# A change to a kernel

A Trainium2 kernel in raw Bass. Each change is traced through the code before it is run; then its result is given, and at the end why.

## The inputs

The reference program's inputs, by name, type and shape:

~~~text
x: float32 [6250, 256]
src: int32 [100000]
dst: int32 [100000]
edge_attr_8: float32 [100000, 8]
edge_type_8: int32 [100000]
L0_gnn_Wq: float32 [256, 256]
L0_gnn_Wk: float32 [256, 256]
L0_gnn_Wv: float32 [256, 256]
L0_gnn_Wo: float32 [256, 256]
L0_ffn_W1: float32 [256, 1024]
L0_ffn_b1: float32 [1024]
L0_ffn_Wg: float32 [1024, 8]
L0_ffn_bg: float32 [8]
L0_ffn_Wd: float32 [8, 1024, 256]
L0_ffn_bd: float32 [8, 256]
L1_gnn_W: float32 [8, 256, 256]
L1_gnn_attn_src: float32 [8, 32]
L1_gnn_attn_dst: float32 [8, 32]
L1_ffn_router_w: float32 [8, 256]
L1_ffn_w1: float32 [8, 256, 256]
L1_ffn_b1: float32 [8, 256]
L1_ffn_w2: float32 [8, 256, 256]
L1_ffn_b2: float32 [8, 256]
~~~

## The kernel

This version passes the check below. Parts that the changes do not touch are left out, as marked.

~~~python
from contextlib import ExitStack
import concourse.bass as bass
from concourse import mybir
ALU = mybir.AluOpType
ACT = mybir.ActivationFunctionType
AX = mybir.AxisListType
F32 = mybir.dt.float32
BF16 = mybir.dt.bfloat16
I32 = mybir.dt.int32
U32 = mybir.dt.uint32
P = 128
N, FEAT, HEADS = 6250, 256, 8
DH = FEAT // HEADS
E = 100000
RELS = 8
EXPERTS = 8
HID = 1024
BLOCKS = 50
# ... lines 19 to 23 left out
IT = 16
CHUNKS = 16
STEPS = -(-(TILES + LAST_BLOCK) // IT) * IT
ITS = STEPS // IT
SPAD = STEPS + IT
CS = SPAD // CHUNKS
SGROUPS = -(-SPAD // P)
# ... lines 31 to 35 left out
PACK = 64
# ... lines 37 to 45 left out
def end_phase(nc, m):
    nc.clear_and_free_semaphores(m.phase_sems)
    m.phase_sems = []
    nc.all_engine_barrier()
def sems(nc, m, prefix, names):
    return {n: new_sem(nc, m, f"{prefix}_{n}") for n in names.split()}
def hold(eng, m):
    eng.sem_inc(m.passed, 1)
class Link:
    def __init__(self, eng, sem):
        self.eng, self.sem, self.n = eng, sem, 0
    def __call__(self, ins):
        self.n += 1
        ins.then_inc(self.sem, 1)
        self.eng.wait_ge(self.sem, self.n)
# ... lines 61 to 66 left out
        block = ctx.enter_context(nc.Block())
        @block.gpsimd
        def _(pool):
            link = Link(pool, s["pool"])
            link(pool.memset(m.ident[:, :], 0.0))
            link(pool.affine_select(out=m.ident[:, :], in_=m.ident[:, :], compare_op=ALU.not_equal, fill=1.0,
                                    base=0, pattern=[[-1, 128]], channel_multiplier=1))
            pool.iota(tmp[:, :], pattern=[[1, 128]], base=0, channel_multiplier=0).then_inc(s["raw"], 1)
            pool.iota(hm[:, :], pattern=[[128, 2], [-DH, 8]], base=0, channel_multiplier=1).then_inc(s["raw"], 1)
            pool.memset(m.e_const[:, :], 2.718281828459045)
            pool.memset(m.mhalf[:, :], -0.5)
            link(pool.memset(m.ones_row[:, :], 1.0))
# ... lines 79 to 89 left out
def merge_path(nc, m, d):
    with ExitStack() as ctx:
        s = sems(nc, m, "path", "load pool link rows psb jt jtc jout g0 g1 g2 gt gc sent end")
        sb = lambda n, sh, dt: ctx.enter_context(nc.sbuf_tensor(f"path_{n}", sh, dt))
# ... lines 94 to 107 left out
        sent = sb("sent", [1, 2], I32)
# ... lines 109 to 116 left out
        block = path.enter_context(nc.Block())
# ... lines 118 to 137 left out
        def _(pool):
            pool.iota(tile_i[:, :], pattern=[[1, TILES]], base=0, channel_multiplier=0).then_inc(s["pool"], 1)
            pool.iota(step_i[:, :], pattern=[[P, SGROUPS]], base=0, channel_multiplier=1).then_inc(s["pool"], 1)
            pool.wait_ge(s["rows"], 1)
            for t, table in enumerate(tables):
                for k in range(SGROUPS):
                    pool.indirect_dma_start(
                        out=raw[t][:, k, :], out_offset=None, in_=table[:, :],
                        in_offset=bass.IndirectOffsetOnAxis(ap=tsel_i[:, k:k + 1], axis=0)).then_inc((s["g0"], s["g1"], s["g2"])[t], 16)
        @block.vector
        def _(dve):
# ... lines 149 to 166 left out
            dve.tensor_copy(tsel_i[:, :], tsel[:, :]).then_inc(s["rows"], 1)
            dve.wait_ge(s["jt"], 1)
            link(dve.tensor_copy(jt[:, :], pjt[:, :]))
            of = lambda i: jt[:, :].rearrange("k (q i) -> k q i", i=4)[:, :, i]
# ... lines 171 to 178 left out
        def _(pe):
            pe.wait_ge(s["psb"], 1)
            for c in range(2):
                mm = pe.matmul(pend[:, c, 0:half], m.ones_row[0:1, :], last_f[0:1, c * half:(c + 1) * half],
                               start=True, stop=True)
            mm.then_inc(s["psb"], 1)
            pe.wait_ge(s["rows"], 1)
            pe.transpose(pjt[:, :], bsel[:, :], m.ident[:, :]).then_inc(s["jt"], 1)
# ... lines 187 to 190 left out
        typf = ctx2.enter_context(nc.sbuf_tensor("turn_typ", [P, SGROUPS * P], F32))
        srcf = ctx2.enter_context(nc.sbuf_tensor("turn_src", [P, SGROUPS * P], F32))
        dstf = ctx2.enter_context(nc.sbuf_tensor("turn_dst", [P, SGROUPS * P], F32))
        relmask = ctx2.enter_context(nc.sbuf_tensor("turn_relmask", [P, SPAD * RELS], BF16))
# ... lines 195 to 197 left out
        def _(pe):
            for i in range(3 * SGROUPS):
                if i >= 4:
                    pe.wait_ge(t["tc"], i - 3)
                pe.transpose(pt[i % 4][:, 0:P], rawf[i // SGROUPS][:, i % SGROUPS, :], m.ident[:, :]).then_inc(t["tp"], 1)
        @block2.vector
        def _(dve):
# ... lines 205 to 209 left out
            link = Link(dve, t["link"])
            dve.tensor_copy(m.idx_src[:, :], srcf[:, 0:SPAD])
            link(dve.scalar_tensor_tensor(srcf[:, 0:SPAD], srcf[:, 0:SPAD], float(RELS), typf[:, 0:SPAD], ALU.mult, ALU.add))
# ... lines 213 to 220 stand in the diff
        @block2.sync
        def _(sp):
            sp.wait_ge(t["masked"], 1)
            sp.dma_start(d["relmask"][:, :], relmask[:, :]).then_inc(t["out"], 16)
            sp.wait_ge(t["out"], 16)
def shared(nc, ctx, m):
    sb = lambda n, sh, dt: ctx.enter_context(nc.sbuf_tensor(n, sh, dt))
# ... lines 228 to 231 left out
    m.iota_f = sb("iota_f", [P, P], F32)
    m.ones_row = sb("ones_row", [1, P], F32)
    m.e_const = sb("e_const", [P, HEADS], F32)
    m.mhalf = sb("mhalf", [P, 1], F32)
    m.hmask = sb("hmask", [P, 16], F32)
# ... lines 237 to 243 left out
def has(t, count):
    return not isinstance(t, int) or 0 <= t < count
def need(eng, sem, value):
    if not isinstance(value, int) or value > 0:
        eng.wait_ge(sem, value)
# ... lines 249 to 266 left out
def attention_layer(nc, m, d):
# ... lines 268 to 274 left out
    LEAD = 3
# ... lines 276 to 278 left out
    with ExitStack() as ctx:
# ... lines 280 to 284 left out
        sb = lambda nm, sh, dt: ctx.enter_context(nc.sbuf_tensor(f"attn_{nm}", sh, dt))
        KV = sb("KV", [P, RING * IT, ROW], F32)
        stage = sb("stage", [P, RING * IT], I32)
        OHB = sb("OHB", [P, IT, P], BF16)
        far = sb("far", [P, 4, P], F32)
# ... lines 290 to 306 left out
        CH = ctx.enter_context(nc.psum_tensor("attn_CH", [P, 512], F32))
# ... lines 308 to 546 left out
                        dve.tensor_tensor_scan(A[:, :], runs[:, j, 0:P], TB[:, :], -BIG, ALU.add, ALU.max).then_inc(s["scan"], 1)
# ... lines 548 to 550 left out
                        dve.tensor_tensor_scan(A[:, ::-1], runs[:, j, P:0:-1], A[:, ::-1], -BIG, ALU.add, ALU.max).then_inc(s["scan"], 1)
# ... lines 552 to 554 left out
                        dve.tensor_copy(carry[0:1, :, 1:IT], row_l.rearrange("p (h s) -> p h s", s=IT)[:, :, 0:IT - 1]).then_inc(s["rows_l"], 1)
# ... lines 556 to 563 left out
                        dve.scalar_tensor_tensor(B[:, :], runs[:, j, P:2 * P], col_f, A[:, :], ALU.add, ALU.max).then_inc(s["most"], 1)
# ... lines 565 to 569 left out
                        dve.scalar_tensor_tensor(B[:, :], runs[:, j, 2 * P:3 * P], col_l, B[:, :], ALU.add, ALU.max).then_inc(s["most"], 1)
# ... lines 571 to 630 left out
def pipeline(eng, body, lead, lag, count):
    turns = (count - lead - 4) // 2
    for t in range(-lead, 4):
        body(t, t % 2)
    with eng.Fori(0, turns) as it:
        for i in range(2):
            body(it * 2 + (4 + i), i)
    for t in range(4 + 2 * turns, count + lag):
        body(t, t % 2)
# ... lines 640 to 644 left out
def norm_front(nc, m, ctx, name, tiles, banks=2):
    f = Shared()
    f.s = sems(nc, m, name, "stats mv eps rstd normed turned yT")
    sb = lambda nm, sh, dt: ctx.enter_context(nc.sbuf_tensor(f"{name}_{nm}", sh, dt))
# ... lines 649 to 660 left out
def front_scale(pool, m, f, t, i):
    if has(t, f.tiles):
        pool.wait_ge(f.s["mv"], t + 1)
        need(pool, f.s["normed"], t - 1)
        norm_scale(pool, m, f.mv[:, i, :], f.rstd[:, i:i + 1], f.s["eps"], t + 1, f.s["rstd"])
# ... lines 666 to 683 left out
def project_attention(nc, m, d):
    with ExitStack() as ctx:
# ... lines 686 to 688 left out
        sb = lambda nm, sh, dt: ctx.enter_context(nc.sbuf_tensor(f"qkv_{nm}", sh, dt))
        f = norm_front(nc, m, ctx, "qkv", BLOCKS)
        W = sb("W", [P, 2, 3 * FEAT], F32)
        X = sb("X", [P, 2, FEAT], F32)
        KV = sb("KV", [P, 2, 2 * FEAT], F32)
        Q = [ctx.enter_context(nc.psum_tensor(f"qkv_Q{i}", [P, 512], F32)) for i in range(2)]
        KVP = [ctx.enter_context(nc.psum_tensor(f"qkv_KV{i}", [P, 512], F32)) for i in range(2)]
        LEAD = 5
# ... lines 697 to 717 left out
            def _(pool):
                pipeline(pool, lambda t, i: front_scale(pool, m, f, t + 4, i), LEAD, 1, BLOCKS)
            @block.scalar
            def _(act):
                def body(t, i):
                    if has(t, BLOCKS):
                        act.wait_ge(s["mm"], t + 1)
                        need(act, s["kv_free"], t - 1)
                        act.copy(KV[:, i, :], KVP[i][:, :]).then_inc(s["kv_out"], 1)
                    front_copy(act, act.copy, f, t + 2, i, s["mm"])
                pipeline(act, body, LEAD, 1, BLOCKS)
            @block.vector
            def _(dve):
                def body(t, i):
                    front_norm(dve, f, X[:, (i + 1) % 2, :], t + 3, (i + 1) % 2)
                    if has(t + 4, BLOCKS):
                        slot_wait(dve, x_in[i], t + 4, 16)
                        front_stats(dve, m, f, X[:, i, :], t + 4, i)
                    if has(t, BLOCKS):
                        dve.wait_ge(s["mm"], t + 1)
                        dve.tensor_scalar(m.node[:, bass.ds(t * NUMC + NUMC, FEAT)], Q[i][:, 0:FEAT], QSCALE, None,
                                          ALU.mult).then_inc(s["q_out"], 1)
                pipeline(dve, body, LEAD, 1, BLOCKS)
# ... lines 741 to 763 left out
def attend_and_route(nc, m, d):
# ... lines 765 to 771 stand in the diff
        f = norm_front(nc, m, ctx, "gate", BLOCKS)
        Wo = sb("Wo", [P, 2, FEAT], F32)
        W1 = sb("W1", [P, 2, HID], F32)
        b1 = sb("b1", [P, KC], F32)
        Wg = sb("Wg", [P, KC, EXPERTS], F32)
        bg = sb("bg", [P, EXPERTS], F32)
        zeros = sb("zeros", [P, SORTED * FEAT // 8], F32)
        X = sb("X", [P, 2, FEAT], F32)
        O = sb("O", [P, 2, FEAT], F32)
# ... lines 781 to 786 stand in the diff
        HB = [ctx.enter_context(nc.psum_tensor(f"gate_HB{i}", [P, 512], F32)) for i in range(2)]
        LOADS = 7
        LEAD = 6
        node = lambda t, a, b: m.node[:, bass.ds(t * NUMC + a, b - a)]
        with nc.Block() as block:
            @block.sync
            def _(sp):
# ... lines 794 to 804 left out
                def body(t, i):
# ... lines 806 to 815 left out
                    if has(t + 2, BLOCKS):
                        slot_wait(sp, saved[i], t + 2, 16)
                        sp.sem_inc(s["y_saved"], 1)
                pipeline(sp, body, LEAD, 1, BLOCKS)
                sp.wait_ge(s["filled"], 16 * 8)
# ... lines 821 to 827 stand in the diff
                def body(t, i):
                    if has(t, BLOCKS):
                        need(act, s["gated"], t - 1)
                        for c in range(KC):
                            if c % 4 == 0:
                                act.wait_ge(s["hidden"], t * 2 + (c // 4 + 1))
                            act.activation(HT[:, i, c * P:(c + 1) * P], HB[c // 4][:, (c % 4) * P:(c % 4 + 1) * P],
                                           ACT.Gelu, bias=b1[:, c:c + 1]).then_inc(s["gelu"], 1)
                pipeline(act, body, LEAD, 1, BLOCKS)
# ... lines 837 to 868 left out
            def _(dve):
                dve.wait_ge(s["w"], 16 * LOADS)
                def body(t, i):
                    j = (i + 1) % 2
                    if has(t + 3, BLOCKS):
                        need(dve, s["y_saved"], t + 2)
# ... lines 875 to 883 stand in the diff
                        slot_wait(dve, x_in[i], n, 16)
                        dve.tensor_tensor(node(n, 0, FEAT), X[:, i, :], OUT[:, 0:FEAT], ALU.add).then_inc(s["x1"], 1)
# ... lines 886 to 889 left out
                    if has(n, BLOCKS):
# ... lines 891 to 896 stand in the diff
                        dve.wait_ge(s["clipped"], n + 1)
# ... lines 898 to 905 left out
def hidden_features(pe, s, yT, W1, HB, turned, t):
    KC = HID // P
    pe.wait_ge(turned, t + 1)
    for c in range(KC):
        if c % 4 == 0:
            need(pe, s["gelu"], t * KC + (c + 4 - KC))
        for k in range(2):
            mm = pe.matmul(HB[c // 4][:, (c % 4) * P:(c % 4 + 1) * P], W1[:, k, c * P:(c + 1) * P],
                           yT[:, k * P:(k + 1) * P], start=(k == 0), stop=(k == 1))
        if c % 4 == 3:
            mm.then_inc(s["hidden"], 1)
# ... lines 917 to 928 stand in the diff
        top = sb("top", [P, BLOCKS], F32)
# ... lines 930 to 932 left out
        pidx = sb("pidx", [P, 1], F32)
        before = sb("before", [P, P], F32)
# ... lines 935 to 939 left out
        over = sb("over", [1, SORTED * EXPERTS], F32)
# ... lines 941 to 968 stand in the diff
                link(dve.tensor_reduce(m.prob[:, :], grid(ex), AX.X, ALU.max))
                link(dve.tensor_tensor(grid(hot), grid(ex), per_row(m.prob), ALU.is_equal))
# ... lines 971 to 973 left out
                dve.sem_inc(s["chosen"], 1)
# ... lines 975 to 1000 left out
                link(dve.tensor_tensor(over[0:1, :].rearrange("p (t e) -> p t e", e=EXPERTS),
                                       m.iota_f[0:1, 0:SORTED].unsqueeze(2).to_broadcast([1, SORTED, EXPERTS]),
                                       ends[ea][0:1, :].unsqueeze(1).to_broadcast([1, SORTED, EXPERTS]), ALU.is_ge))
# ... lines 1004 to 1015 stand in the diff
        to = ctx.enter_context(nc.sbuf_tensor("scatter_to", [P, SLOTS], I32))
        with nc.Block() as block:
            @block.sync
            def _(sp):
                def load(n, q):
# ... lines 1021 to 1031 stand in the diff
                    dve.tensor_copy(to[:, q:q + 1], m.slot[:, bass.ds(n, 1)]).then_inc(s["staged"], 1)
                for q in range(SLOTS):
                    stage(q, q)
                with dve.Fori(0, ROUNDS - 1) as it:
                    for q in range(SLOTS):
                        dve.wait_ge(out[q], it * 16 + 16)
                        stage(it * SLOTS + (SLOTS + q), q)
            @block.gpsimd
            def _(pool):
                def scatter(q):
# ... lines 1042 to 1051 left out
                    pool.wait_ge(out[q], 16 * ROUNDS)
# ... lines 1053 to 1066 stand in the diff
        R = sb("R", [P, 2, FEAT], F32)
# ... lines 1068 to 1084 stand in the diff
                        need(sp, s["turned"], n - 1)
# ... lines 1086 to 1093 left out
                    if has(n, SORTED):
                        slot_wait(sp, stored[i], n, 16)
                        sp.sem_inc(s["row_free"], 1)
# ... lines 1097 to 1103 stand in the diff
                        for c in range(KC):
                            if c % 4 == 0:
                                act.wait_ge(s["hidden"], t * 2 + (c // 4 + 1))
                            act.activation(HT[:, i, c * P:(c + 1) * P], HB[c // 4][:, (c % 4) * P:(c % 4 + 1) * P],
                                           ACT.Gelu, bias=b1[:, c:c + 1]).then_inc(s["gelu"], 1)
# ... lines 1109 to 1115 stand in the diff
                        hidden_features(pe, s, YT[:, i, :], W1, HB, s["yT"], t)
                    if has(t - 1, SORTED):
# ... lines 1118 to 1128 stand in the diff
                        slot_wait(pe, y_in[i], n, 16)
                        need(pe, s["yT"], n - 1)
                        for k in range(2):
                            mm = pe.transpose(T[i][:, k * P:(k + 1) * P], Y[:, i, k * P:(k + 1) * P], m.ident[:, :])
                        mm.then_inc(s["turned"], 1)
                pipeline(pe, body, LEAD, 2, SORTED)
            @block.vector
            def _(dve):
# ... lines 1137 to 1145 stand in the diff
                        need(dve, s["hidden"], (n - 1) * 2)
                        dve.tensor_copy(YT[:, i, :], T[i][:, 0:FEAT]).then_inc(s["yT"], 1)
# ... lines 1148 to 1172 stand in the diff
        LEAD = 7
# ... lines 1174 to 1184 stand in the diff
                        sp.wait_ge(s["x2"], n + 1)
                        hold(sp, m)
                        sp.dma_start(d["x2"][bass.ds(n * P, P), :], node(n)).then_inc(kept[j], 16)
                    if has(t + 2, BLOCKS):
                        slot_wait(sp, kept[i], t + 2, 16)
                        sp.sem_inc(s["x2_kept"], 1)
# ... lines 1191 to 1196 left out
                    if has(n, BLOCKS):
# ... lines 1198 to 1204 stand in the diff
                    n = t + 6
                    if has(n, BLOCKS):
                        pool.wait_ge(s["staged"], n + 1)
# ... lines 1208 to 1215 left out
            def _(act):
                def body(t, i):
                    if has(t, BLOCKS):
                        need(act, s["rows_free"], t - 1)
                        for g in range(4):
                            act.wait_ge(s["mm"], t * 4 + (g + 1))
                            act.copy(by_rel(i)[:, 2 * g:2 * g + 2, 0:FEAT],
                                     HP[g][:, :].rearrange("p (r c) -> p r c", r=2)).then_inc(s["h_out"], 1)
                    front_copy(act, act.copy, f, t + 2, i, s["mm"], 4)
# ... lines 1225 to 1243 stand in the diff
                        front_norm(dve, f, node(t + 3), t + 3, j)
                    if has(t + 4, BLOCKS):
                        dve.wait_ge(s["x2"], t + 5)
# ... lines 1247 to 1257 left out
                        dve.tensor_copy(row_of[:, j:j + 1], m.slot[:, bass.ds(n, 1)]).then_inc(s["staged"], 1)
                    if has(t, BLOCKS):
                        dve.wait_ge(s["sc_mm"], t + 1)
                        need(dve, s["rows_free"], t - 1)
                        dve.tensor_copy(by_rel(i)[:, :, FEAT:NUMC],
                                        SP_[i][:, 0:RH].rearrange("p (r h) -> p r h", h=HEADS)).then_inc(s["sc_out"], 1)
                        dve.tensor_copy(m.sd[:, bass.ds(t * RH, RH)].rearrange("p (h r) -> p h r", r=RELS),
                                        SP_[i][:, RH:2 * RH].rearrange("p (r h) -> p h r", h=HEADS)).then_inc(s["d_out"], 1)
# ... lines 1266 to 1280 stand in the diff
                        need(pe, s["sc_out"], t - 1)
                        need(pe, s["d_out"], t - 1)
# ... lines 1283 to 1294 left out
def run_tables(nc, m, d):
    with ExitStack() as ctx:
# ... lines 1297 to 1299 left out
        sb = lambda nm, sh, dt: ctx.enter_context(nc.sbuf_tensor(f"runs_{nm}", sh, dt))
# ... lines 1301 to 1315 left out
        with nc.Block() as block:
            @block.sync
            def _(sp):
                sp.wait_ge(s["copied"], 1)
                for k in range(SGROUPS):
                    rows = P if k < SGROUPS - 1 else left
                    at = k * P * P
# ... lines 1323 to 1351 left out
            def _(pool):
                pool.iota(step_i[:, :], pattern=[[1, 1]], base=0, channel_multiplier=1).then_inc(s["step"], 1)
                for k in range(SGROUPS):
                    if k >= 2:
                        pool.wait_ge(kept[k % 2], 16 * (k // 2))
                    pool.indirect_dma_start(out=attr[:, k % 2, :], out_offset=None, in_=d["attr"][:, :],
                                            in_offset=bass.IndirectOffsetOnAxis(ap=m.tile_of_step[:, k:k + 1], axis=0)
                                            ).then_inc(attr_in[k % 2], 16)
            @block.tensor
            def _(pe):
                pe.wait_ge(s["scaled"], 4)
                pe.transpose(pl[:, :], whole[:, :, :].rearrange("p a b -> p (a b)"), m.ident[:, :]).then_inc(s["turned"], 1)
# ... lines 1364 to 1397 left out
def relational_layer(nc, m, d):
    RH = RELS * HEADS
# ... lines 1400 to 1406 left out
    SUMS = 3
# ... lines 1408 to 1418 stand in the diff
        far = sb("far", [P, 4, P], F32)
# ... lines 1420 to 1437 left out
        CH = ctx.enter_context(nc.psum_tensor("rel_CH", [P, 512], F32))
# ... lines 1439 to 1443 left out
        def blocks_of(g, engine):
            packed = nc.values_load_multi_w_load_instructions(m.jgroup[0:1, bass.ds(g, 1)], engines=[engine],
                                                              min_val=0, max_val=(PACK << IT) - 1)[1][0]
# ... lines 1447 to 1451 left out
        with nc.Block() as block:
            @block.sync
            def _(sp):
                def body(k, i, turn):
                    if has(k, G):
# ... lines 1457 to 1462 left out
                        every_head = lambda row: row[:, 0:IT - 1].unsqueeze(1).to_broadcast([1, HEADS, IT - 1])
                        sp.dma_start(lw[0:1, i, 0:HEADS * IT].rearrange("o (h s) -> o h s", s=IT)[:, :, 1:IT], every_head(line(0))
# ... lines 1465 to 1470 stand in the diff
            def _(pool):
# ... lines 1472 to 1483 left out
            def _(act):
# ... lines 1485 to 1499 left out
                def masks(k, i, q):
                    if has(k, G):
                        need(act, s["sums"], (k - RING) * IT + (4 * q + 4))
                        act.wait_ge(s["far"], k * IT + (4 * q + 4))
                        at = i * IT + 4 * q
# ... lines 1505 to 1606 left out
            def _(dve):
                def dst_products(k, h):
# ... lines 1609 to 1615 stand in the diff
                def dst_scores(k, h):
                    if has(k, G):
                        dve.wait_ge(s["q_used"], k * 2 + (h + 1))
# ... lines 1619 to 1626 left out
                def weigh(c, j, v):
                    if has(c, G) and v < PAIRS:
                        at = j * IT + 2 * v
                        rows = V[:, at:at + 2, 0:FEAT].rearrange("p s (a b) -> p s a b", b=DH)
# ... lines 1631 to 1655 left out
                        dve.tensor_tensor_scan(A[:, :], runs[:, j, 0:P], T, -BIG, ALU.add, ALU.max).then_inc(s["scan"], 1)
                        dve.wait_ge(s["scan"], 2 * g + 1)
                        dve.tensor_tensor_scan(A[:, ::-1], runs[:, j, P:0:-1], A[:, ::-1], -BIG, ALU.add, ALU.max).then_inc(s["scan"], 1)
# ... lines 1659 to 1661 left out
                        dve.tensor_copy(carry[0:1, :, 1:IT], row_l.rearrange("p (h s) -> p h s", s=IT)[:, :, 0:IT - 1]).then_inc(s["rows_l"], 1)
# ... lines 1663 to 1670 left out
                        dve.scalar_tensor_tensor(B[:, :], runs[:, j, P:2 * P], col_f, A[:, :], ALU.add, ALU.max).then_inc(s["most"], 1)
                        dve.wait_ge(s["most"], 2 * g + 1)
                        dve.scalar_tensor_tensor(B[:, :], runs[:, j, 2 * P:3 * P], col_l, B[:, :], ALU.add, ALU.max).then_inc(s["most"], 1)
# ... lines 1674 to 1689 left out
                dve.memset(carry[0:1, :, 0:1], -BIG)
# ... lines 1691 to 1696 stand in the diff
                    score(g, j, turn)
# ... lines 1698 to 1727 left out
def feed_forward_top2(nc, m, d):
    PAIRS = EXPERTS // 2
    CH = 2 * EXPERTS
    ROUTE, MIX, SUMS = 16, EXPERTS + 1, 3
    with ExitStack() as ctx:
        s = sems(nc, m, "moe", "w summed x3 based logits route powed c_turned cT bias_out hidden gelu experts mixed stored")
        x_in = [new_sem(nc, m, f"moe_x_in{i}") for i in range(2)]
        sb = lambda nm, sh, dt: ctx.enter_context(nc.sbuf_tensor(f"moe_{nm}", sh, dt))
        f = norm_front(nc, m, ctx, "moe", BLOCKS, banks=1)
        Wr = sb("Wr", [P, 2, EXPERTS], F32)
        W1 = sb("W1", [P, 2, EXPERTS * FEAT], F32)
        b1 = sb("b1", [P, CH], F32)
        W2 = sb("W2", [P, 2, EXPERTS * FEAT], F32)
        b2 = sb("b2", [EXPERTS, FEAT], F32)
        X = sb("X", [P, 2, FEAT], F32)
# ... lines 1743 to 1748 left out
        ex = sb("ex", [P, EXPERTS], F32)
# ... lines 1750 to 1753 left out
        SMALL = ctx.enter_context(nc.psum_tensor("moe_SMALL", [P, 512], F32))
        bias_out, logits, c_turned = SMALL[:, 0:FEAT], SMALL[:, FEAT:FEAT + EXPERTS], SMALL[0:EXPERTS, 384:384 + P]
# ... lines 1756 to 1758 left out
        LOADS = 8
        LEAD = 7
        with nc.Block() as block:
# ... lines 1762 to 1783 left out
            def _(pool):
                def body(t, i):
                    n = t + 1
                    if has(n, BLOCKS):
                        pool.wait_ge(s["route"], n * ROUTE + 3)
                        pool.tensor_tensor(ex[:, :], m.e_const[:, :], L[:, :], ALU.pow).then_inc(s["powed"], 1)
                    front_scale(pool, m, f, t + 4, i)
                pipeline(pool, body, LEAD, 1, BLOCKS)
            @block.scalar
            def _(act):
                act.wait_ge(s["w"], 16 * LOADS)
                def body(t, i):
                    if has(t, BLOCKS):
                        for c in range(CH):
                            g = c // 4
                            if c % 4 == 0:
                                act.wait_ge(s["hidden"], t * PAIRS + (g + 1))
                                need(act, s["experts"], t * PAIRS + (g + 1 - PAIRS))
                            act.activation(HT[:, c, :], HB[g % 2][:, (c % 4) * P:(c % 4 + 1) * P], ACT.Gelu,
                                           bias=b1[:, c:c + 1]).then_inc(s["gelu"], 1)
                pipeline(act, body, LEAD, 1, BLOCKS)
# ... lines 1805 to 1854 left out
            def _(dve):
# ... lines 1856 to 1883 left out
                def body(t, i):
# ... lines 1885 to 1905 left out
                    if has(n, BLOCKS):
# ... lines 1907 to 1909 left out
                        heads = node(n).rearrange("p (h c) -> p h c", c=DH)
# ... lines 1911 to 1918 left out
                    front_copy(dve, dve.tensor_copy, f, t + 2, i, s["hidden"], PAIRS)
                    mix_pair(t, i, 2)
                pipeline(dve, body, LEAD, 1, BLOCKS)
def program(nc, d):
    with ExitStack() as ctx:
# ... lines 1924 to 1931 left out
        m.node = ctx.enter_context(nc.sbuf_tensor("node", [P, (BLOCKS + 1) * NUMC], F32))
        project_attention(nc, m, d)
        end_phase(nc, m)
        attention_layer(nc, m, d)
# ... lines 1936 to 1957 stand in the diff
def by_partition(w):
# ... lines 1959 to 1997 left out
def kernel(**inputs):
# ... lines 1999 to 2002 left out
    def rows(a, n, fill=0):
# ... lines 2004 to 2026 left out
~~~

## The check

Each version is built for the chip and then run in the instruction-level simulator with its race detector on. The run must end, and the outputs must be finite and agree with the reference within bounds. A version can fail by a data race, a semaphore race, a deadlock, NaN or inf, wrong values, a read of memory that it has not written, or a refusal by the build. The simulator fills memory that was never written with NaN and refuses most reads of bytes that still belong to an earlier tile. The race detector takes semaphore waits and drains, with what follows from them, as order. Queue order serves between TensorE's matmuls and transposes, except in the row-tile case below; on another engine it does not order a compute instruction's write after an earlier compute instruction's read, whatever the distance. It also counts as data races, when nothing orders them, two engines on one PSUM bank and 32-partition quadrant, reads included; two matmuls from different row tiles of one tiling mode into one bank and quadrant; and two Pool instructions in which different Q7 cores both read or both write the same 16 partitions, the cores being counted from each operand's start partition. A wait on an engine's compute instruction covers its earlier compute instructions. Most reads of SBUF or PSUM bytes last written under another tensor's name are refused, padding included.

## Change 1, to the kernel above

~~~diff
--- before.py
+++ after.py
@@ -213,8 +213,8 @@
             dve.tensor_copy(m.idx_rel[:, :], srcf[:, 0:SPAD])
             link(dve.scalar_tensor_tensor(m.dst_in[:, :], jb[:, :], -float(P), dstf[:, 0:SPAD], ALU.mult, ALU.add))
             tm = relmask[:, :].rearrange("p (s r) -> p s r", r=RELS)
-            for r in range(RELS):
-                link(dve.tensor_scalar(tm[:, :, r], typf[:, 0:SPAD], float(r), None, ALU.is_equal))
+            link(dve.tensor_tensor(tm, typf[:, 0:SPAD].unsqueeze(2).to_broadcast([P, SPAD, RELS]),
+                                   m.iota_f[:, 0:RELS].unsqueeze(1).to_broadcast([P, SPAD, RELS]), ALU.is_equal))
             dve.memset(m.same[:, 0:1], 0.0)
             link(dve.tensor_tensor(m.same[:, 1:SPAD], jb[:, 1:SPAD], jb[:, 0:SPAD - 1], ALU.is_equal))
             dve.sem_inc(t["masked"], 1)
@@ -765,7 +765,7 @@
     KC = HID // P
     with ExitStack() as ctx:
         s = sems(nc, m, "gate", "w zeroed filled clipped inverted o_ready o_turned oT attn_out x1 hidden gelu gated logits "
-                 "saved0 saved1 y_saved")
+                 "saved0 saved1 y_saved most shifted powed")
         x_in = [new_sem(nc, m, f"gate_x_in{i}") for i in range(2)]
         saved = (s["saved0"], s["saved1"])
         sb = lambda nm, sh, dt: ctx.enter_context(nc.sbuf_tensor(f"gate_{nm}", sh, dt))
@@ -781,6 +781,9 @@
         OT = sb("OT", [P, 2, FEAT], F32)
         HT = sb("HT", [P, 2, HID], F32)
         r = sb("r", [P, 2, HEADS], F32)
+        most = sb("most", [P, 1], F32)
+        LS = sb("LS", [P, 2, EXPERTS], F32)
+        logits = sb("logits", [P, EXPERTS], F32)
         TO = ctx.enter_context(nc.psum_tensor("gate_TO", [P, 512], F32))
         OUT = ctx.enter_context(nc.psum_tensor("gate_OUT", [P, 512], F32))
         LG = ctx.enter_context(nc.psum_tensor("gate_LG", [P, 512], F32))
@@ -821,7 +824,14 @@
             @block.gpsimd
             def _(pool):
                 pool.memset(zeros[:, :], 0.0).then_inc(s["zeroed"], 1)
-                pipeline(pool, lambda t, i: front_scale(pool, m, f, t + 4, i), LEAD, 1, BLOCKS)
+                def body(t, i):
+                    front_scale(pool, m, f, t + 4, i)
+                    n, j = t - 1, (i + 1) % 2
+                    if has(n, BLOCKS):
+                        pool.wait_ge(s["shifted"], t)
+                        pool.tensor_tensor(m.ex[:, bass.ds(n * EXPERTS, EXPERTS)], m.e_const[:, :], LS[:, j, :], ALU.pow
+                                           ).then_inc(s["powed"], 1)
+                pipeline(pool, body, LEAD, 1, BLOCKS)
             @block.scalar
             def _(act):
                 act.wait_ge(s["w"], 16 * LOADS)
@@ -875,9 +885,12 @@
                         front_norm(dve, f, node(t + 3, 0, FEAT), t + 3, j)
                     if has(t - 1, BLOCKS):
                         dve.wait_ge(s["gated"], t)
-                        dve.tensor_tensor(m.logits[:, bass.ds((t - 1) * EXPERTS, EXPERTS)], LG[:, 0:EXPERTS],
-                                          bg[:, :], ALU.add).then_inc(s["logits"], 1)
+                        need(dve, s["shifted"], t - 1)
+                        dve.tensor_tensor(logits[:, :], LG[:, 0:EXPERTS], bg[:, :], ALU.add).then_inc(s["logits"], 1)
                     front_copy(dve, dve.tensor_copy, f, t + 2, i, s["hidden"], 2)
+                    if has(t - 1, BLOCKS):
+                        dve.wait_ge(s["logits"], t)
+                        dve.tensor_reduce(most[:, :], logits[:, :], AX.X, ALU.max).then_inc(s["most"], 1)
                     n = t + 4
                     if has(n, BLOCKS):
                         dve.wait_ge(s["attn_out"], n + 1)
@@ -891,6 +904,10 @@
                         dve.wait_ge(s["o_turned"], n + 1)
                         need(dve, s["attn_out"], n - 1)
                         dve.tensor_copy(OT[:, j, :], TO[:, 0:FEAT]).then_inc(s["oT"], 1)
+                    if has(t - 1, BLOCKS):
+                        dve.wait_ge(s["most"], t)
+                        need(dve, s["powed"], t - 2)
+                        dve.tensor_scalar(LS[:, j, :], logits[:, :], most[:, 0:1], None, ALU.subtract).then_inc(s["shifted"], 1)
                     n = t + 6
                     if has(n, BLOCKS):
                         dve.tensor_scalar(r[:, i, :], node(n, FEAT, NUMC), 1e-30, None, ALU.max).then_inc(s["clipped"], 1)
@@ -917,12 +934,15 @@
 def sort_by_expert(nc, m, d):
     BE = BLOCKS * EXPERTS
     with ExitStack() as ctx:
-        s = sems(nc, m, "sort", "link shifted powed pidx counted chosen")
+        s = sems(nc, m, "sort", "link pidx counted chosen a wn w heads fold folded")
         sb = lambda nm, sh, dt: ctx.enter_context(nc.sbuf_tensor(f"sort_{nm}", sh, dt))
         grid = lambda a: a[:, :].rearrange("p (b e) -> p b e", e=EXPERTS)
         per_row = lambda a: a[:, :].unsqueeze(2).to_broadcast([P, BLOCKS, EXPERTS])
         per_expert = lambda a: a[:, 0:EXPERTS].unsqueeze(1).to_broadcast([P, BLOCKS, EXPERTS])
-        ex = sb("ex", [P, BE], F32)
+        ex = m.ex
+        WN = sb("WN", [P, 2, RELS * FEAT], F32)
+        heads = sb("heads", [P, 4], F32)
+        AB = sb("AB", [P, 2, 2 * HEADS], F32)
         hot = sb("hot", [P, BE], F32)
         pick = sb("pick", [P, BE], F32)
         sums = [sb(f"sums{i}", [P, BE], F32) for i in range(2)]
@@ -941,28 +961,51 @@
         tile_f = sb("tile_f", [1, SORTED], F32)
         WITHIN = ctx.enter_context(nc.psum_tensor("sort_within", [P, 512], F32))
         TOTAL = ctx.enter_context(nc.psum_tensor("sort_total", [P, 512], F32))
+        SP_ = [ctx.enter_context(nc.psum_tensor(f"sort_S{i}", [P, 512], F32)) for i in range(2)]
+        RH = RELS * HEADS
+        KC = HID // P
+        fold = lambda h, r: SP_[h][:, r * 2 * HEADS:(r + 1) * 2 * HEADS]
         with nc.Block() as block:
+            @block.sync
+            def _(sp):
+                sp.dma_start(heads[:, :], d["att"][:, :]).then_inc(s["a"], 16)
+                for k in range(2):
+                    sp.dma_start(WN[:, k, :], d["wr_n"][k * P:(k + 1) * P, :]).then_inc(s["wn"], 16)
+                for k in range(2):
+                    sp.dma_start(m.W1[:, k, :], d["w1"][k * P:(k + 1) * P, :]).then_inc(s["w"], 16)
+                sp.dma_start(m.b1[:, :], d["b1"][:, :]).then_inc(s["w"], 16)
+                for k in range(KC):
+                    sp.dma_start(m.Wd[:, k, :], d["wd"][k * P:(k + 1) * P, :]).then_inc(s["w"], 16)
+                sp.wait_ge(s["w"], 16 * (3 + KC))
             @block.gpsimd
             def _(pool):
                 pool.iota(pidx_i[:, :], pattern=[[1, 1]], base=0, channel_multiplier=1).then_inc(s["pidx"], 1)
-                pool.wait_ge(s["shifted"], 1)
-                pool.tensor_tensor(grid(ex), per_expert(m.e_const), grid(m.logits), ALU.pow).then_inc(s["powed"], 1)
             @block.tensor
             def _(pe):
+                pe.wait_ge(s["wn"], 32)
+                pe.wait_ge(s["heads"], 4)
+                for h in range(2):
+                    for r in range(RELS):
+                        for k in range(2):
+                            mm = pe.matmul(fold(h, r), WN[:, k, r * FEAT + h * P:r * FEAT + (h + 1) * P], AB[:, k, :],
+                                           start=(k == 0), stop=(k == 1))
+                    mm.then_inc(s["fold"], 1)
                 pe.wait_ge(s["chosen"], 1)
                 pe.matmul(WITHIN[:, 0:BE], before[:, :], hot[:, :], start=True, stop=True)
                 pe.matmul(TOTAL[:, 0:BE], ones[:, :], hot[:, :], start=True, stop=True).then_inc(s["counted"], 1)
             @block.vector
             def _(dve):
                 link = Link(dve, s["link"])
-                link(dve.tensor_reduce(top[:, :], grid(m.logits), AX.X, ALU.max))
-                dve.tensor_tensor(grid(m.logits), grid(m.logits), per_row(top), ALU.subtract).then_inc(s["shifted"], 1)
                 dve.wait_ge(s["pidx"], 1)
                 link(dve.tensor_copy(pidx[:, :], pidx_i[:, :]))
                 link(dve.tensor_scalar(before[:, :], m.iota_f[:, :], pidx[:, 0:1], None, ALU.is_gt))
                 link(dve.memset(ones[:, :], 1.0))
                 link(dve.tensor_scalar(numbers[:, :], m.iota_f[:, 0:EXPERTS], -float(EXPERTS), None, ALU.add))
-                dve.wait_ge(s["powed"], 1)
+                dve.wait_ge(s["a"], 16)
+                for k in range(2):
+                    for j in range(2):
+                        dve.tensor_scalar(AB[:, k, j * HEADS:(j + 1) * HEADS], m.hmask[:, k * HEADS:(k + 1) * HEADS],
+                                          heads[:, 2 * j + k:2 * j + k + 1], None, ALU.mult).then_inc(s["heads"], 1)
                 link(dve.tensor_reduce(inv[:, :], grid(ex), AX.X, ALU.add))
                 link(dve.reciprocal(inv[:, :], inv[:, :]))
                 link(dve.tensor_tensor(grid(ex), grid(ex), per_row(inv), ALU.mult))
@@ -1004,12 +1047,19 @@
                 link(dve.tensor_reduce(tile_f[:, :], over[0:1, :].rearrange("p (t e) -> p t e", e=EXPERTS), AX.X, ALU.add))
                 link(dve.tensor_scalar(tile_f[:, :], tile_f[:, :], float(EXPERTS - 1), None, ALU.min))
                 link(dve.tensor_copy(m.tile_expert[:, :], tile_f[:, :]))
+                dve.wait_ge(s["fold"], 2)
+                for h in range(2):
+                    for j in range(2):
+                        at = RELS * FEAT + j * RH
+                        dve.tensor_copy(m.WX[:, h, at:at + RH].rearrange("p (r h) -> p r h", h=HEADS),
+                                        SP_[h][:, 0:2 * RH].rearrange("p (r h) -> p r h", h=2 * HEADS)[
+                                            :, :, j * HEADS:(j + 1) * HEADS]).then_inc(s["folded"], 1)
 def scatter_rows(nc, m, d):
     SLOTS = 5
     ROUNDS = BLOCKS // SLOTS
     assert ROUNDS * SLOTS == BLOCKS
     with ExitStack() as ctx:
-        s = sems(nc, m, "scatter", "staged sent")
+        s = sems(nc, m, "scatter", "staged w")
         y_in = [new_sem(nc, m, f"scatter_in{i}") for i in range(SLOTS)]
         out = [new_sem(nc, m, f"scatter_out{i}") for i in range(SLOTS)]
         Y = ctx.enter_context(nc.sbuf_tensor("scatter_Y", [P, SLOTS, FEAT], F32))
@@ -1021,11 +1071,15 @@
                     sp.dma_start(Y[:, q, :], d["y_tab"][bass.ds(n * P, P), :]).then_inc(y_in[q], 16)
                 for q in range(SLOTS):
                     load(q, q)
+                sp.dma_start(m.bd[:, :], d["bd"][0:1, :].to_broadcast([P, EXPERTS * FEAT])).then_inc(s["w"], 16)
+                for k in range(2):
+                    sp.dma_start(m.WX[:, k, 0:RELS * FEAT], d["wr_t"][k * P:(k + 1) * P, :]).then_inc(s["w"], 16)
                 with sp.Fori(0, ROUNDS - 1) as it:
                     for q in range(SLOTS):
                         sp.wait_ge(out[q], it * 16 + 16)
                         hold(sp, m)
                         load(it * SLOTS + (SLOTS + q), q)
+                sp.wait_ge(s["w"], 48)
             @block.vector
             def _(dve):
                 def stage(n, q):
@@ -1053,14 +1107,11 @@
 def expert_of_sorted(nc, m, d):
     KC = HID // P
     with ExitStack() as ctx:
-        s = sems(nc, m, "exp", "w yT hidden gelu turned made out stored0 stored1 row_free")
+        s = sems(nc, m, "exp", "yT hidden gelu turned made out stored0 stored1 row_free")
         y_in = [new_sem(nc, m, f"exp_y_in{i}") for i in range(2)]
         stored = (s["stored0"], s["stored1"])
         sb = lambda nm, sh, dt: ctx.enter_context(nc.sbuf_tensor(f"exp_{nm}", sh, dt))
-        W1 = sb("W1", [P, 2, HID], F32)
-        b1 = sb("b1", [P, KC], F32)
-        Wd = sb("Wd", [P, KC, EXPERTS * FEAT], F32)
-        bd = sb("bd", [1, EXPERTS * FEAT], F32)
+        W1, b1, Wd, bd = m.W1, m.b1, m.Wd, m.bd
         Y = sb("Y", [P, 2, FEAT], F32)
         YT = sb("YT", [P, 2, FEAT], F32)
         HT = sb("HT", [P, 2, HID], F32)
@@ -1068,17 +1119,10 @@
         T = [ctx.enter_context(nc.psum_tensor(f"exp_T{i}", [P, 512], F32)) for i in range(2)]
         HB = [ctx.enter_context(nc.psum_tensor(f"exp_HB{i}", [P, 512], F32)) for i in range(2)]
         RB = [ctx.enter_context(nc.psum_tensor(f"exp_RB{i}", [P, 512], F32)) for i in range(2)]
-        LOADS = 4 + KC
         LEAD = 4
         with nc.Block() as block:
             @block.sync
             def _(sp):
-                for k in range(2):
-                    sp.dma_start(W1[:, k, :], d["w1"][k * P:(k + 1) * P, :]).then_inc(s["w"], 16)
-                sp.dma_start(b1[:, :], d["b1"][:, :]).then_inc(s["w"], 16)
-                sp.dma_start(bd[:, :], d["bd"][:, :]).then_inc(s["w"], 16)
-                for k in range(KC):
-                    sp.dma_start(Wd[:, k, :], d["wd"][k * P:(k + 1) * P, :]).then_inc(s["w"], 16)
                 def body(t, i):
                     n, j = t + 4, (i + 1) % 2
                     if has(n, SORTED):
@@ -1097,7 +1141,6 @@
                 pipeline(sp, body, LEAD, 2, SORTED)
             @block.scalar
             def _(act):
-                act.wait_ge(s["w"], 16 * LOADS)
                 def body(t, i):
                     if has(t, SORTED):
                         need(act, s["made"], t - 1)
@@ -1109,7 +1152,6 @@
                 pipeline(act, body, LEAD, 2, SORTED)
             @block.tensor
             def _(pe):
-                pe.wait_ge(s["w"], 16 * LOADS)
                 def body(t, i):
                     j = (i + 1) % 2
                     if has(t, SORTED):
@@ -1118,11 +1160,9 @@
                         e = pe.value_load(m.tile_expert[0:1, bass.ds(t - 1, 1)], min_val=0, max_val=EXPERTS - 1)
                         pe.wait_ge(s["gelu"], t * KC)
                         need(pe, s["out"], t - 2)
-                        pe.matmul(RB[j][:, 0:FEAT], m.ones_row[0:1, :], bd[0:1, bass.ds(e * FEAT, FEAT)],
-                                  start=True, stop=False)
                         for c in range(KC):
                             mm = pe.matmul(RB[j][:, 0:FEAT], HT[:, j, c * P:(c + 1) * P],
-                                           Wd[:, c, bass.ds(e * FEAT, FEAT)], start=False, stop=(c == KC - 1))
+                                           Wd[:, c, bass.ds(e * FEAT, FEAT)], start=(c == 0), stop=(c == KC - 1))
                         mm.then_inc(s["made"], 1)
                     n = t + 2
                     if has(n, SORTED):
@@ -1137,9 +1177,10 @@
                 def body(t, i):
                     j = (i + 1) % 2
                     if has(t - 1, SORTED):
+                        e = dve.value_load(m.tile_expert[0:1, bass.ds(t - 1, 1)], min_val=0, max_val=EXPERTS - 1)
                         dve.wait_ge(s["made"], t)
                         need(dve, s["row_free"], t - 2)
-                        dve.tensor_copy(R[:, j, :], RB[j][:, 0:FEAT]).then_inc(s["out"], 1)
+                        dve.tensor_tensor(R[:, j, :], RB[j][:, 0:FEAT], bd[:, bass.ds(e * FEAT, FEAT)], ALU.add).then_inc(s["out"], 1)
                     n = t + 2
                     if has(n, SORTED):
                         dve.wait_ge(s["turned"], n + 1)
@@ -1148,25 +1189,20 @@
                 pipeline(dve, body, LEAD, 2, SORTED)
 def project_relations(nc, m, d):
     RH = RELS * HEADS
-    COLS = RELS * FEAT + 2 * RH
     with ExitStack() as ctx:
-        s = sems(nc, m, "pr", "w a fold folded mm sc_mm h_out sc_out d_out stored0 stored1 rows_free "
-                 "staged x2 kept0 kept1 x2_kept link masks")
+        s = sems(nc, m, "pr", "mm sc_mm h_out sc_out d_out stored0 stored1 rows_free "
+                 "staged x2 kept0 kept1 x2_kept")
         r_in = [new_sem(nc, m, f"pr_r_in{i}") for i in range(2)]
         kept = (s["kept0"], s["kept1"])
         stored = (s["stored0"], s["stored1"])
         sb = lambda nm, sh, dt: ctx.enter_context(nc.sbuf_tensor(f"pr_{nm}", sh, dt))
         f = norm_front(nc, m, ctx, "pr", BLOCKS)
-        WX = sb("WX", [P, 2, COLS], F32)
-        WN = sb("WN", [P, 2, RELS * FEAT], F32)
-        a = sb("a", [P, 4], F32)
-        AB = sb("AB", [P, 2, 2 * HEADS], F32)
+        WX = m.WX
         R = sb("R", [P, 2, FEAT], F32)
         row_of = sb("row_of", [P, 2], I32)
         H = sb("H", [P, 2, RELS * NUMC], F32)
         HP = [ctx.enter_context(nc.psum_tensor(f"pr_H{i}", [P, 512], F32)) for i in range(4)]
         SP_ = [ctx.enter_context(nc.psum_tensor(f"pr_S{i}", [P, 512], F32)) for i in range(2)]
-        fold = lambda h, r: SP_[h][:, r * 2 * HEADS:(r + 1) * 2 * HEADS]
         h_rows = d["h_tab"].rearrange("(n r) c -> n (r c)", r=RELS)
         by_rel = lambda i: H[:, i, :].rearrange("p (r c) -> p r c", c=NUMC)
         node = lambda t: m.node[:, bass.ds(t * NUMC, FEAT)]
@@ -1174,11 +1210,6 @@
         with nc.Block() as block:
             @block.sync
             def _(sp):
-                for k in range(2):
-                    sp.dma_start(WX[:, k, 0:RELS * FEAT], d["wr_t"][k * P:(k + 1) * P, :]).then_inc(s["w"], 16)
-                    sp.dma_start(WN[:, k, :], d["wr_n"][k * P:(k + 1) * P, :]).then_inc(s["w"], 16)
-                sp.dma_start(a[:, :], d["att"][:, :]).then_inc(s["a"], 16)
-                sp.dma_start(m.relmask[:, :], d["relmask"][:, :]).then_inc(s["masks"], 16)
                 def body(t, i):
                     n, j = t + 3, (i + 1) % 2
                     if has(n, BLOCKS):
@@ -1198,7 +1229,6 @@
                         slot_wait(sp, stored[j], n, 16)
                         sp.sem_inc(s["rows_free"], 1)
                 pipeline(sp, body, LEAD, 1, BLOCKS)
-                sp.wait_ge(s["masks"], 16)
             @block.gpsimd
             def _(pool):
                 def body(t, i):
@@ -1225,19 +1255,6 @@
                 pipeline(act, body, LEAD, 1, BLOCKS)
             @block.vector
             def _(dve):
-                link = Link(dve, s["link"])
-                dve.wait_ge(s["a"], 16)
-                for k in range(2):
-                    for j in range(2):
-                        link(dve.tensor_scalar(AB[:, k, j * HEADS:(j + 1) * HEADS], m.hmask[:, k * HEADS:(k + 1) * HEADS],
-                                               a[:, 2 * j + k:2 * j + k + 1], None, ALU.mult))
-                dve.wait_ge(s["fold"], 2)
-                for h in range(2):
-                    for j in range(2):
-                        at = RELS * FEAT + j * RH
-                        dve.tensor_copy(WX[:, h, at:at + RH].rearrange("p (r h) -> p r h", h=HEADS),
-                                        SP_[h][:, 0:2 * RH].rearrange("p (r h) -> p r h", h=2 * HEADS)[
-                                            :, :, j * HEADS:(j + 1) * HEADS]).then_inc(s["folded"], 1)
                 def body(t, i):
                     j = (i + 1) % 2
                     if has(t + 3, BLOCKS):
@@ -1266,15 +1283,6 @@
                 pipeline(dve, body, LEAD, 1, BLOCKS)
             @block.tensor
             def _(pe):
-                pe.wait_ge(s["w"], 64)
-                pe.wait_ge(s["link"], 4)
-                for h in range(2):
-                    for r in range(RELS):
-                        for k in range(2):
-                            mm = pe.matmul(fold(h, r), WN[:, k, r * FEAT + h * P:r * FEAT + (h + 1) * P], AB[:, k, :],
-                                           start=(k == 0), stop=(k == 1))
-                    mm.then_inc(s["fold"], 1)
-                pe.wait_ge(s["folded"], 4)
                 def body(t, i):
                     if has(t, BLOCKS):
                         pe.wait_ge(f.s["yT"], t + 1)
@@ -1408,11 +1416,12 @@
     assert SUMS == RING and IT % SUMS == 1
     LEAD = 3
     with ExitStack() as ctx:
-        s = sems(nc, m, "rel", "staged far masks turned turned_sb q_rows q_used reduced scored sg_turned scan rows row_sums rows_l "
+        s = sems(nc, m, "rel", "rel_of staged far masks turned turned_sb q_rows q_used reduced scored sg_turned scan rows row_sums rows_l "
                  "cols most neg exp w_turned w_copied rows_f fac_in fac_out fac_less factor rescaled rescale weighted sums added cleared")
         v_in = [new_sem(nc, m, f"rel_v_in{i}") for i in range(RING)]
         runs_in = [new_sem(nc, m, f"rel_runs_in{i}") for i in range(RING)]
         sb = lambda nm, sh, dt: ctx.enter_context(nc.sbuf_tensor(f"rel_{nm}", sh, dt))
+        rel_of = sb("of", [P, SPAD * RELS], BF16)
         V = sb("V", [P, RING * IT, NUMC], F32)
         stage = sb("stage", [P, RING * IT], I32)
         OH = sb("OH", [P, RING * IT, P], F32)
@@ -1465,6 +1474,7 @@
                                      ).then_inc(runs_in[i], 16)
                         sp.dma_start(lw[0:1, i, HEADS * IT:HEADS * IT + 1], line(0)[:, IT - 1:IT]).then_inc(runs_in[i], 16)
                         sp.dma_start(lb[0:1, i, :, 0:IT - 1], every_head(line(1))).then_inc(runs_in[i], 16)
+                sp.dma_start(rel_of[:, :], d["relmask"][:, :]).then_inc(s["rel_of"], 16)
                 sp.wait_ge(s["cleared"], 1)
                 thirds(sp, body, PERIODS)
             @block.gpsimd
@@ -1609,7 +1619,7 @@
                     if has(k, G):
                         dve.wait_ge(s["q_rows"], k * QUADS + (2 * h + 2))
                         need(dve, s["reduced"], k * 2 + h)
-                        rel = m.relmask[:, bass.ds(k * (IT * RELS) + h * RH, RH)].rearrange("p (a r) -> p a r", r=RELS)
+                        rel = rel_of[:, bass.ds(k * (IT * RELS) + h * RH, RH)].rearrange("p (a r) -> p a r", r=RELS)
                         dve.tensor_tensor(prod[:, :].rearrange("p (a h r) -> p a h r", h=HEADS, r=RELS),
                                           QP[h][:, :].rearrange("p (a h r) -> p a h r", h=HEADS, r=RELS),
                                           rel.unsqueeze(2).to_broadcast([P, 8, HEADS, RELS]), ALU.mult).then_inc(s["q_used"], 1)
@@ -1691,6 +1701,7 @@
                 dve.memset(back[0:1, HEADS * IT:HEADS * IT + 1], -BIG)
                 dve.memset(m.node[:, :], 0.0).then_inc(s["cleared"], 1)
                 dve.wait_ge(s["cleared"], 1)
+                dve.wait_ge(s["rel_of"], 16)
                 def body(k, i, turn):
                     g, j = k - 1, (i + 2) % 3
                     c, n = k - 2, (i + 1) % 3
@@ -1936,22 +1947,29 @@
         end_phase(nc, m)
         with ExitStack() as routes:
             sb = lambda nm, sh, dt: routes.enter_context(nc.sbuf_tensor(nm, sh, dt))
-            m.logits = sb("logits", [P, BLOCKS * EXPERTS], F32)
+            m.ex = sb("exps", [P, BLOCKS * EXPERTS], F32)
             m.prob = sb("prob", [P, BLOCKS], F32)
             m.slot = sb("slot", [P, BLOCKS], I32)
             m.tile_expert = sb("tile_expert", [1, SORTED], I32)
             attend_and_route(nc, m, d)
             end_phase(nc, m)
-            sort_by_expert(nc, m, d)
-            end_phase(nc, m)
-            scatter_rows(nc, m, d)
-            end_phase(nc, m)
-            expert_of_sorted(nc, m, d)
-            end_phase(nc, m)
             m.sd = sb("sd", [P, BLOCKS * RELS * HEADS], F32)
-            m.relmask = sb("rel_of", [P, SPAD * RELS], BF16)
-            project_relations(nc, m, d)
-            end_phase(nc, m)
+            with ExitStack() as relations:
+                m.WX = relations.enter_context(nc.sbuf_tensor("WX", [P, 2, RELS * FEAT + 2 * RELS * HEADS], F32))
+                with ExitStack() as experts:
+                    sb = lambda nm, sh, dt: experts.enter_context(nc.sbuf_tensor(nm, sh, dt))
+                    m.W1 = sb("W1", [P, 2, HID], F32)
+                    m.b1 = sb("b1", [P, HID // P], F32)
+                    m.Wd = sb("Wd", [P, HID // P, EXPERTS * FEAT], F32)
+                    m.bd = sb("bd", [P, EXPERTS * FEAT], F32)
+                    sort_by_expert(nc, m, d)
+                    end_phase(nc, m)
+                    scatter_rows(nc, m, d)
+                    end_phase(nc, m)
+                    expert_of_sorted(nc, m, d)
+                    end_phase(nc, m)
+                project_relations(nc, m, d)
+                end_phase(nc, m)
             relational_layer(nc, m, d)
             end_phase(nc, m)
         feed_forward_top2(nc, m, d)
~~~

### Trace

1. Hunks in order.
- merge_path: eight `tensor_scalar` compares into `tm` become one broadcast `tensor_tensor` over `typf` and `m.iota_f`.
- attend_and_route: semaphores `most shifted powed`; tiles `most`, `LS`, `logits`; the Pool body gains a pow into `m.ex`; the Vector body gains a max and a subtract.
- sort_by_expert: loses its own shift and pow; gains loads of `heads`, `WN`, `m.W1`, `m.b1`, `m.Wd`, fold matmuls into two more PSUM banks, and copies into `m.WX`.
- scatter_rows: loads `m.bd` (broadcast) and `m.WX[:, k, 0:2048]`; `sent` becomes `w`.
- expert_of_sorted: weights come from `m`; the bias matmul becomes a Vector add with a register offset.
- project_relations: loads, fold and mask load go away.
- relational_layer: `rel_of` becomes local, with its own load and wait.
- program: allocation scopes are rearranged.

2. Compare: output `[P, 848, 8]` at (s, r) is typf[s] == iota_f[r], with r 0..7. This equals the old loop if `iota_f` holds 0,1,2..., which its use as an index row in `before` requires. It is an SBUF-only Vector op with both inputs starting at partition 0, so the skew hazard in the Trainium skill's VectorE page does not arise. `link(...)` orders the write before `sem_inc(t["masked"], 1)`, and the sync store waits for that.

3. Gate, Vector side. Does a trip reuse a tile too early? At t=1 (i=1, j=0), `gated>=1`; `shifted` need is 0; `logits` is written, count 1. The max waits `logits>=1`, making `most` 1; the subtract waits `most>=1`, writes LS[0], `shifted` 1. At t=2, `need(shifted, 1)` precedes the rewrite of `logits`, and also covers `most`, whose last reader was that subtract. At t=3, LS[0] is rewritten after `need(powed, 1)`, the pow of n=0 that read it. At t=50 the need is `powed>=48`, which is n=47 in slot 1; n=49 also uses slot 1. Slots and counts agree.

4. Gate, Pool side. At t=1, n=0, j=0 it waits `shifted>=1` and reads LS[0]; at t=50, n=49, j=1 it waits for 50. `m.ex[:, n*8 : n*8+8]` covers 400 columns over fifty trips, and `e_const` and LS are both `[P, 8]` in SBUF. The exponent is logit minus row maximum, so at most 0: finite, with one entry equal to 1.

5. Can Pool and Vector lock? Pool trip t-1 issues the scale of t+3, then waits for the shift of Vector trip t-1. Vector trip t starts with the norm of t+3, fed by that scale, which stands before the Pool wait. Vector trip t's subtract needs the pow of Pool trip t-2. Pool trip t-2 needs the shift of Vector trip t-2. Every edge goes back to an earlier trip or an earlier line, so no cycle forms. `LG` is still released by `logits`, incremented by the instruction that reads the bank.

6. Names: could tile `gate_logits` clash with semaphore `gate_logits`, or `sort_heads` likewise? The original merge_path has both a semaphore and a tile `path_sent`, so that pairing is accepted by the builder. Tile `rel_of` appears once now, since the routes-level one is gone.

7. Sort. Sync loads: `a` 16, `wn` 32, and `w` 2+1+8 = 11 loads, 176; `wait_ge(s["w"], 16 * (3 + KC))` is 176. Shared semaphores are only waited on at full totals. Vector waits `a`, makes four AB pieces in different columns, each incrementing `heads`; PE waits 4 and `wn` 32. PE then waits `chosen`, which Vector reaches without needing `fold`. Vector waits `fold>=2` only at the end, so there is no circle.

8. Fold data. fold(h, r) is 16 columns in bank h. The k=0 matmul has start, k=1 adds, before the next r begins. The Trainium skill on PSUM says start clears bits of the whole bank, not data; earlier groups are already closed, so their sums remain. Columns 0:128 and all 128 partitions are written before the copies. `WITHIN` and `TOTAL` are other banks, so Vector's reads meet no PE write in one bank.

9. Softmax in sort: `ex` is summed, inverted and scaled, then maxed into `m.prob`. Its bytes were written under the name `exps` by Pool in the previous block. `top` is no longer used in printed code. Row maxima still have the same argmax up to rounding, as before.

10. Scatter. `w` gets 1+2 loads, 48, and the wait is 48. WX columns 0:2048 come here and 2048:2176 from sort; both parts are `[P, 2, ...]` under the name `WX`. Left-out Pool lines would need to be free of `sent`; they are not printed, and no fault is shown.

11. Expert. The removed `w` waits are replaced by sync waits in earlier phases followed by `end_phase`, whose barrier is all-engine. RB[j] now starts at c==0, so bits are cleared before accumulation. Vector loads `e` for t-1, the same index PE uses, and adds bd at e*256 (at most 1792, end 2048). Only one PSUM input is used. bd is now on all 128 partitions, matching the `[P, 256]` output. `out` still frees the bank and `row_free` still guards R.

12. Project_relations: removed waits `w`, `link`, `folded`, `masks` had producers that are also removed. WX is complete before the phase. Left-out lines might name `COLS` or `link`; nothing printed does so.

13. Relational: sync issues the load of 848*8 bf16 before `wait_ge(cleared, 1)`; Vector waits `rel_of>=16` before any body, and the printed reader `dst_products` is on Vector. The DRAM source was stored and waited on in merge_path. To enter its body Sync needs only `cleared`, which Vector increments before its wait.

14. Space, sort phase, assuming NUMC=264, SPAD=848 and SORTED about 58: node 53856, sd 12800, exps/prob/slot/tile_expert about 2232, WX 17408, experts 8192+32+65536+8192 = 81952: 168248. Sort tiles: WN 16384, four 1600-byte grids, `over` 1856 and small ones, about 26700. That makes about 194950, and visible shared tiles (four step tables at 3392 if 4-byte, ident, iota, ones_row) add about 15200: about 210200 of about 212800. Left-out globals keep the total from being formed exactly; it is tight, with no overflow shown. The expert phase replaces 26700 by 14336 and is smaller. PSUM: four printed banks in sort.

15. Weighing: no race, cycle or unwritten read was found. The riskiest new access is LS, shared between Vector and Pool, closed by `need(dve, s["powed"], t - 2)` and `pool.wait_ge(s["shifted"], t)`. The remaining doubt is the SBUF total in sort and lines left out. The forecast is a pass.

Verdict before the run: it passes the check (chance of passing: 80 in 100).

### Result

The version passed the check. It also gave the right result on a Trainium2 chip.

## Why change 1 passed

A near version failed with a data race:

~~~text
RaceCondition: Single-core race (core 0)
WRITE(gate_logits) without proper synchronization with prior op READ(gate_logits) which is DVE instruction #3791, but this WRITE is only synchronized with DVE instructions through #3789.
Prior Instruction I-9806 : DVE TensorScalarPtr wait:S[gate_powed]>=42 out=[dt.float32@gate_LS_set+8:[[16, 128], [1, 8]]] in=[dt.float32@gate_logits_set:[[8, 128], [1, 8]], dt.float32@gate_most_set:[[1, 128], [1, 1]]] op0=AluOpType.subtract reverse0=False op1=AluOpType.bypass reverse1=False apply_transpose=False is_tensor_scalar_addr=False is_scalar_tensor_tensor=False is_tensor_tensor_scan=False negate_second_output=False  update:S[gate_shifted]++1
[cut]
~~~

From that version to this one:

~~~diff
--- before.py
+++ after.py
@@ -886,4 +886,5 @@
                     if has(t - 1, BLOCKS):
                         dve.wait_ge(s["gated"], t)
+                        need(dve, s["shifted"], t - 1)
                         dve.tensor_tensor(logits[:, :], LG[:, 0:EXPERTS], bg[:, :], ALU.add).then_inc(s["logits"], 1)
                     front_copy(dve, dve.tensor_copy, f, t + 2, i, s["hidden"], 2)
~~~

The easy place to break is the single-buffered `logits` tile. Vector writes it with the bias add, reads it with the max, and reads it again with the subtract into `LS[:, j, :]`. The next trip overwrites it. The check's rule says that outside TensorE, queue order does not order a write after an earlier read. The line `need(dve, s["shifted"], t - 1)` supplies that order: the previous trip's subtract raises `shifted` to t - 1.

The near version lacks exactly this line. Its message names the prior op as a `TensorScalarPtr` subtract waiting `S[gate_powed]>=42`. With `need(dve, s["powed"], t - 2)` that is t = 44, where j = 1, matching `gate_LS_set+8`. It reads `gate_logits`. The write is synchronized only through #3789, while the read is #3791. The writing instruction is cut from the message; it is likely the bias add of t = 45, which here needs `shifted` at 44, the value that very subtract produces.

The same wait covers `most`, whose last reader is that subtract. `LS` has two slots, guarded by `need(dve, s["powed"], t - 2)` against Pool's pow.

The trace in hindsight. The forecast was right. Step 3 decided it: it named `need(shifted, 1)` before the rewrite of `logits` and recounted the slots correctly.

Step 5 is false in "Every edge goes back to an earlier trip or an earlier line". Pool trip t waits `shifted` at t, which the same-numbered Vector trip raises at its subtract. There is still no cycle, since Vector trip t needs the scale from Pool trip t - 1 and the pow of Pool trip t - 2, and nothing from Pool trip t.

Step 15 closes on `LS` and omits `need(dve, s["shifted"], t - 1)`, the line that the near run proves necessary.

Steps 10, 12 and 14 rested on left-out lines or assumed sizes such as SPAD=848. The result settles that nothing unseen used a removed name and that SBUF fits.

To carry over. When a change adds a single-buffered tile that one non-TensorE engine writes and reads each trip, find the wait before the next trip's write that covers the last read; under this check, queue order there does not count.
